# Filler matmuls that keep the tensor engine busy during the prologue, the first Q round trip and the tail of the first attention layer

A Trainium2 kernel in raw Bass, reviewed for correctness before it was run.

## The reference

~~~python
import numpy as np
import jax
import jax.numpy as jnp
def _softmax(x, axis=-1):
    return jax.nn.softmax(x, axis=axis)
def _gelu(x):
    return jax.nn.gelu(x, approximate=True)
def _silu(x):
    return jax.nn.silu(x)
def _sigmoid(x):
    return jax.nn.sigmoid(x)
def _layernorm(x, axis=-1, eps=1e-05):
    m = jnp.mean(x, axis=axis, keepdims=True)
    v = jnp.var(x, axis=axis, keepdims=True)
    return (x - m) / jnp.sqrt(v + eps)
def _scatter_add(tgt, idx, src, axis=0):
    return tgt.at[idx].add(src)
def _segment_sum(src, seg, n):
    return jax.ops.segment_sum(src, seg, n)
kernel_name = 'mk_flamingo_gated_d2_seqx_r8_8f7188'
def setup_inputs(seed: int=0):
    np.random.seed(seed)
    _w = jnp.asarray
    def _rec_inputs():
        import jax
        import jax.numpy as jnp
        _rk = jax.random.key(seed)
        x = 7.22e-05 + 1 * jax.random.normal(jax.random.fold_in(_rk, 1), (16, 128, 128), jnp.float32)
        _lenS = 128 - jax.random.randint(jax.random.fold_in(_rk, 7), (16,), 0, max(1, 128 // 4) + 1, jnp.int32)
        _lenS2 = 120 - jax.random.randint(jax.random.fold_in(_rk, 8), (16,), 0, max(1, 120 // 4) + 1, jnp.int32)
        _ctx_1024P = jax.random.normal(jax.random.fold_in(_rk, 11), (16, 16, 128), jnp.float32)
        _ctx_1024c = jax.random.dirichlet(jax.random.fold_in(_rk, 511), 0.3 * jnp.ones((16,), jnp.float32), (16, 120))
        _ctx_1024t = jnp.einsum('bsk,bkd->bsd', _ctx_1024c, _ctx_1024P)
        _ctx_1024t = _ctx_1024t * jax.lax.rsqrt(jnp.mean(jnp.square(_ctx_1024t)) + 1e-12) * 0.953939
        ctx_1024 = 4.13588e-05 + 0.999923 * (_ctx_1024t + 0.3 * jax.random.normal(jax.random.fold_in(_rk, 611), (16, 120, 128), jnp.float32))
        _validS = jnp.arange(128)[None, :] < _lenS[:, None]
        _validS2 = jnp.arange(120)[None, :] < _lenS2[:, None]
        _causal = jnp.tril(jnp.ones((128, 128), dtype=bool))
        mask_Bx1xSxS2_bk1 = jnp.broadcast_to(_validS2[:, None, None, :], (16, 1, 128, 120))
        _g = jax.random.normal(jax.random.fold_in(_rk, 9001), (2, 2), jnp.float32)
        _g = jnp.sign(_g) * jnp.maximum(jnp.abs(_g), 1.0) + (_g == 0) * 1.0
        g_xattn = _g[0]
        g_ffn = _g[1]
        return (x, ctx_1024, mask_Bx1xSxS2_bk1, g_xattn, g_ffn)
    x, ctx_1024, mask_Bx1xSxS2_bk1, g_xattn, g_ffn = _rec_inputs()
    def _L0_xattn_setup():
        import jax, jax.numpy as jnp
        import numpy as np
        B, S, D, H = (4, 256, 128, 16)
        HD = D // H
        key = jax.random.key(seed)
        ks = jax.random.split(key, 12)
        scale = 1.0 / np.sqrt(D)
        inp = {'queries': jax.random.normal(ks[0], (B, S, D), jnp.float32), 'keys': jax.random.normal(ks[1], (B, S, D), jnp.float32), 'values': jax.random.normal(ks[2], (B, S, D), jnp.float32), 'mask': jax.random.randint(ks[3], (B, 1, S, S), 0, 2).astype(bool), 'Wq': jax.random.normal(ks[4], (D, D), jnp.float32) * scale, 'bq': jnp.zeros((D,), jnp.float32), 'Wk': jax.random.normal(ks[5], (D, D), jnp.float32) * scale, 'bk': jnp.zeros((D,), jnp.float32), 'Wv': jax.random.normal(ks[6], (D, D), jnp.float32) * scale, 'bv': jnp.zeros((D,), jnp.float32), 'Wo': jax.random.normal(ks[7], (D, D), jnp.float32) * scale, 'bo': jnp.zeros((D,), jnp.float32)}
        return inp
    _L0_xattn_all = _L0_xattn_setup()
    _L0_xattn_in = {k: v for k, v in _L0_xattn_all.items() if k in ('Wq', 'bq', 'Wk', 'bk', 'Wv', 'bv', 'Wo', 'bo')}
    del _L0_xattn_all
    def _L0_ffn_setup():
        import jax, jax.numpy as jnp
        import numpy as np
        B, S, D, E, H, K = (4, 256, 128, 8, 64, 2)
        key = jax.random.key(seed)
        ks = jax.random.split(key, 11)
        sc = 0.02
        return {'x': jax.random.normal(ks[0], (B, S, D), dtype=jnp.float32), 'gate_W': jax.random.normal(ks[1], (D, E), dtype=jnp.float32) * sc, 'W1': jax.random.normal(ks[2], (E, D, H), dtype=jnp.float32) * sc, 'b1': jnp.zeros((E, H), dtype=jnp.float32), 'W2': jax.random.normal(ks[3], (E, H, D), dtype=jnp.float32) * sc, 'b2': jnp.zeros((E, D), dtype=jnp.float32), 'Ws1': jax.random.normal(ks[4], (D, H), dtype=jnp.float32) * sc, 'bs1': jnp.zeros((H,), dtype=jnp.float32), 'Ws2': jax.random.normal(ks[5], (H, D), dtype=jnp.float32) * sc, 'bs2': jnp.zeros((D,), dtype=jnp.float32), 'route_scale': jnp.ones((), dtype=jnp.float32)}
    _L0_ffn_all = _L0_ffn_setup()
    _L0_ffn_in = {k: v for k, v in _L0_ffn_all.items() if k in ('gate_W', 'W1', 'b1', 'W2', 'b2', 'Ws1', 'bs1', 'Ws2', 'bs2', 'route_scale')}
    del _L0_ffn_all
    def _L1_xattn_setup():
        import jax, jax.numpy as jnp
        import numpy as np
        MODEL_DIM = 128
        HEADS = 16
        HEAD_DIM = MODEL_DIM // HEADS
        OUT_DIM = 128
        B, S = (2, 256)
        def _split_heads(x):
            b, s, _ = x.shape
            return x.reshape(b, s, HEADS, HEAD_DIM).transpose(0, 2, 1, 3)
        key = jax.random.key(seed)
        ks = jax.random.split(key, 10)
        scale = 1.0 / np.sqrt(MODEL_DIM)
        return {'query': jax.random.normal(ks[0], (B, S, MODEL_DIM), dtype=jnp.float32), 'bank': jax.random.normal(ks[1], (B, S, MODEL_DIM), dtype=jnp.float32), 'Wq': jax.random.normal(ks[2], (MODEL_DIM, MODEL_DIM), dtype=jnp.float32) * scale, 'bq': jnp.zeros((MODEL_DIM,), dtype=jnp.float32), 'Wk': jax.random.normal(ks[3], (MODEL_DIM, MODEL_DIM), dtype=jnp.float32) * scale, 'bk': jnp.zeros((MODEL_DIM,), dtype=jnp.float32), 'Wv': jax.random.normal(ks[4], (MODEL_DIM, MODEL_DIM), dtype=jnp.float32) * scale, 'bv': jnp.zeros((MODEL_DIM,), dtype=jnp.float32), 'Wo': jax.random.normal(ks[5], (OUT_DIM, MODEL_DIM), dtype=jnp.float32) * scale, 'bo': jnp.zeros((OUT_DIM,), dtype=jnp.float32)}
    _L1_xattn_all = _L1_xattn_setup()
    _L1_xattn_in = {k: v for k, v in _L1_xattn_all.items() if k in ('Wq', 'bq', 'Wk', 'bk', 'Wv', 'bv', 'Wo', 'bo')}
    del _L1_xattn_all
    def _L1_ffn_setup():
        import jax, jax.numpy as jnp
        import numpy as np
        DIM = 128
        def _reference_tuple_inner(x, W_r, W_k, W_v, mu_r, mu_k):
            B, T, C = x.shape
            x_prev = jnp.concatenate([jnp.zeros((B, 1, C), x.dtype), x[:, :-1, :]], axis=1)
            xr = mu_r * x + (1.0 - mu_r) * x_prev
            xk = mu_k * x + (1.0 - mu_k) * x_prev
            r = jax.nn.sigmoid(jnp.einsum('btc,dc->btd', xr, W_r))
            k = jnp.einsum('btc,dc->btd', xk, W_k)
            k_act = jnp.square(jax.nn.relu(k))
            out = r * jnp.einsum('btc,dc->btd', k_act, W_v)
            new_state = x[:, -1, :]
            return (out, new_state)
        key = jax.random.key(seed)
        ks = jax.random.split(key, 6)
        B, T, C = (8, 256, DIM)
        x = jax.random.normal(ks[0], (B, T, C), dtype=jnp.float32)
        s = 1.0 / np.sqrt(C)
        W_r = jax.random.uniform(ks[1], (C, C), jnp.float32, -s, s)
        W_k = jax.random.uniform(ks[2], (C, C), jnp.float32, -s, s)
        W_v = jax.random.uniform(ks[3], (C, C), jnp.float32, -s, s)
        mu_r = jax.random.uniform(ks[4], (C,), jnp.float32)
        mu_k = jax.random.uniform(ks[5], (C,), jnp.float32)
        return {'x': x, 'W_r': W_r, 'W_k': W_k, 'W_v': W_v, 'mu_r': mu_r, 'mu_k': mu_k}
    _L1_ffn_all = _L1_ffn_setup()
    _L1_ffn_in = {k: v for k, v in _L1_ffn_all.items() if k in ('W_r', 'W_k', 'W_v', 'mu_r', 'mu_k')}
    del _L1_ffn_all
    return {'x': x, 'ctx_1024': ctx_1024, 'mask_Bx1xSxS2_bk1': mask_Bx1xSxS2_bk1, 'g_xattn': g_xattn, 'g_ffn': g_ffn, 'L0_xattn_Wq': _L0_xattn_in['Wq'], 'L0_xattn_bq': _L0_xattn_in['bq'], 'L0_xattn_Wk': _L0_xattn_in['Wk'], 'L0_xattn_bk': _L0_xattn_in['bk'], 'L0_xattn_Wv': _L0_xattn_in['Wv'], 'L0_xattn_bv': _L0_xattn_in['bv'], 'L0_xattn_Wo': _L0_xattn_in['Wo'], 'L0_xattn_bo': _L0_xattn_in['bo'], 'L0_ffn_gate_W': _L0_ffn_in['gate_W'], 'L0_ffn_W1': _L0_ffn_in['W1'], 'L0_ffn_b1': _L0_ffn_in['b1'], 'L0_ffn_W2': _L0_ffn_in['W2'], 'L0_ffn_b2': _L0_ffn_in['b2'], 'L0_ffn_Ws1': _L0_ffn_in['Ws1'], 'L0_ffn_bs1': _L0_ffn_in['bs1'], 'L0_ffn_Ws2': _L0_ffn_in['Ws2'], 'L0_ffn_bs2': _L0_ffn_in['bs2'], 'L0_ffn_route_scale': _L0_ffn_in['route_scale'], 'L1_xattn_Wq': _L1_xattn_in['Wq'], 'L1_xattn_bq': _L1_xattn_in['bq'], 'L1_xattn_Wk': _L1_xattn_in['Wk'], 'L1_xattn_bk': _L1_xattn_in['bk'], 'L1_xattn_Wv': _L1_xattn_in['Wv'], 'L1_xattn_bv': _L1_xattn_in['bv'], 'L1_xattn_Wo': _L1_xattn_in['Wo'], 'L1_xattn_bo': _L1_xattn_in['bo'], 'L1_ffn_W_r': _L1_ffn_in['W_r'], 'L1_ffn_W_k': _L1_ffn_in['W_k'], 'L1_ffn_W_v': _L1_ffn_in['W_v'], 'L1_ffn_mu_r': _L1_ffn_in['mu_r'], 'L1_ffn_mu_k': _L1_ffn_in['mu_k']}
def reference(x, ctx_1024, mask_Bx1xSxS2_bk1, g_xattn, g_ffn, L0_xattn_Wq, L0_xattn_bq, L0_xattn_Wk, L0_xattn_bk, L0_xattn_Wv, L0_xattn_bv, L0_xattn_Wo, L0_xattn_bo, L0_ffn_gate_W, L0_ffn_W1, L0_ffn_b1, L0_ffn_W2, L0_ffn_b2, L0_ffn_Ws1, L0_ffn_bs1, L0_ffn_Ws2, L0_ffn_bs2, L0_ffn_route_scale, L1_xattn_Wq, L1_xattn_bq, L1_xattn_Wk, L1_xattn_bk, L1_xattn_Wv, L1_xattn_bv, L1_xattn_Wo, L1_xattn_bo, L1_ffn_W_r, L1_ffn_W_k, L1_ffn_W_v, L1_ffn_mu_r, L1_ffn_mu_k):
    import jax
    import jax.numpy as jnp
    def _L0_xattn_ref(queries, keys, values, mask, Wq, bq, Wk, bk, Wv, bv, Wo, bo):
        import jax, jax.numpy as jnp
        import numpy as np
        B, S, D, H = (4, 256, 128, 16)
        HD = D // H
        b, sq, d = queries.shape
        def split_heads(x):
            return x.reshape(b, x.shape[1], H, HD).transpose(0, 2, 1, 3)
        q = split_heads(queries @ Wq + bq)
        k = split_heads(keys @ Wk + bk)
        v = split_heads(values @ Wv + bv)
        scores = jnp.einsum('bhqd,bhkd->bhqk', q, k) / jnp.sqrt(jnp.float32(HD))
        scores = jnp.where(mask, jnp.float32(-1000000000000000.0), scores)
        attn = jax.nn.softmax(scores, axis=-1)
        ctx = jnp.einsum('bhqk,bhkd->bhqd', attn, v)
        ctx = ctx.transpose(0, 2, 1, 3).reshape(b, sq, d)
        return ctx @ Wo + bo
    def _L0_ffn_ref(x, gate_W, W1, b1, W2, b2, Ws1, bs1, Ws2, bs2, route_scale):
        import jax, jax.numpy as jnp
        import numpy as np
        B, S, D, E, H, K = (4, 256, 128, 8, 64, 2)
        scores = jax.nn.sigmoid(x @ gate_W) * route_scale
        topk_scores, topk_idx = jax.lax.top_k(scores, K)
        topk_w = topk_scores / topk_scores.sum(-1, keepdims=True)
        onehot = jax.nn.one_hot(topk_idx, E, dtype=x.dtype)
        gate_full = jnp.einsum('bsk,bske->bse', topk_w, onehot)
        h = jax.nn.gelu(jnp.einsum('bsd,edh->bseh', x, W1) + b1, approximate=False)
        y = jnp.einsum('bseh,ehd->bsed', h, W2) + b2
        expert_out = jnp.einsum('bse,bsed->bsd', gate_full, y)
        shared = jax.nn.gelu(x @ Ws1 + bs1, approximate=False) @ Ws2 + bs2
        return expert_out + shared
    def _L1_xattn_ref(query, bank, Wq, bq, Wk, bk, Wv, bv, Wo, bo):
        import jax, jax.numpy as jnp
        import numpy as np
        MODEL_DIM = 128
        HEADS = 16
        HEAD_DIM = MODEL_DIM // HEADS
        OUT_DIM = 128
        B, S = (2, 256)
        def _split_heads(x):
            b, s, _ = x.shape
            return x.reshape(b, s, HEADS, HEAD_DIM).transpose(0, 2, 1, 3)
        q = _split_heads(query @ Wq.T + bq)
        k = _split_heads(bank @ Wk.T + bk)
        v = _split_heads(bank @ Wv.T + bv)
        score_scale = jnp.sqrt(jnp.float32(HEAD_DIM))
        scores = jnp.einsum('bhqd,bhkd->bhqk', q / score_scale, k)
        attn = jax.nn.softmax(scores, axis=-1)
        ctx = jnp.einsum('bhqk,bhkd->bhqd', attn, v)
        b, h, sq, hd = ctx.shape
        ctx = ctx.transpose(0, 2, 1, 3).reshape(b, sq, MODEL_DIM)
        return ctx @ Wo.T + bo
    def _L1_ffn_ref(x, W_r, W_k, W_v, mu_r, mu_k):
        import jax, jax.numpy as jnp
        import numpy as np
        DIM = 128
        def _reference_tuple_inner(x, W_r, W_k, W_v, mu_r, mu_k):
            B, T, C = x.shape
            x_prev = jnp.concatenate([jnp.zeros((B, 1, C), x.dtype), x[:, :-1, :]], axis=1)
            xr = mu_r * x + (1.0 - mu_r) * x_prev
            xk = mu_k * x + (1.0 - mu_k) * x_prev
            r = jax.nn.sigmoid(jnp.einsum('btc,dc->btd', xr, W_r))
            k = jnp.einsum('btc,dc->btd', xk, W_k)
            k_act = jnp.square(jax.nn.relu(k))
            out = r * jnp.einsum('btc,dc->btd', k_act, W_v)
            new_state = x[:, -1, :]
            return (out, new_state)
        return _reference_tuple_inner(x, W_r, W_k, W_v, mu_r, mu_k)[0]
    x = x + jnp.tanh(g_xattn[0]) * _L0_xattn_ref(_layernorm(x, axis=-1), ctx_1024, ctx_1024, mask_Bx1xSxS2_bk1, L0_xattn_Wq, L0_xattn_bq, L0_xattn_Wk, L0_xattn_bk, L0_xattn_Wv, L0_xattn_bv, L0_xattn_Wo, L0_xattn_bo)
    x = x + jnp.tanh(g_ffn[0]) * _L0_ffn_ref(_layernorm(x, axis=-1), L0_ffn_gate_W, L0_ffn_W1, L0_ffn_b1, L0_ffn_W2, L0_ffn_b2, L0_ffn_Ws1, L0_ffn_bs1, L0_ffn_Ws2, L0_ffn_bs2, L0_ffn_route_scale)
    x = x + jnp.tanh(g_xattn[1]) * _L1_xattn_ref(_layernorm(x, axis=-1), ctx_1024, L1_xattn_Wq, L1_xattn_bq, L1_xattn_Wk, L1_xattn_bk, L1_xattn_Wv, L1_xattn_bv, L1_xattn_Wo, L1_xattn_bo)
    x = x + jnp.tanh(g_ffn[1]) * _L1_ffn_ref(_layernorm(x, axis=-1), L1_ffn_W_r, L1_ffn_W_k, L1_ffn_W_v, L1_ffn_mu_r, L1_ffn_mu_k)
    return x
_drawn_inputs = setup_inputs
def setup_inputs(seed=0):
    import zlib
    import numpy as np
    out = dict(_drawn_inputs(seed))
    spreads = {'g_ffn': (-1.0, 0.6),
     'L0_xattn_bq': (0.0, 0.365),
     'L0_xattn_bk': (0.0, 0.8),
     'L0_xattn_bv': (0.0, 0.1),
     'L0_xattn_bo': (0.0, 0.1),
     'L0_ffn_b1': (0.0, 0.8),
     'L0_ffn_b2': (0.0, 0.1),
     'L0_ffn_bs1': (0.0, 0.8),
     'L0_ffn_bs2': (0.0, 0.1),
     'L1_xattn_bq': (0.0, 0.441),
     'L1_xattn_bk': (0.0, 0.8),
     'L1_xattn_bv': (0.0, 0.1),
     'L1_xattn_bo': (0.0, 0.1)}
    factors = {'L0_ffn_W1': 6.899,
     'L0_ffn_W2': 6.217,
     'L0_ffn_Ws1': 4.812,
     'L0_ffn_Ws2': 4.361,
     'L1_ffn_W_r': 3.769,
     'L1_ffn_mu_r': 8.0}
    for name, (base, spread) in spreads.items():
        noise = np.random.default_rng([zlib.crc32(name.encode()), seed]).standard_normal(out[name].shape)
        drawn = base * np.exp(spread * noise) if base else spread * noise
        out[name] = jnp.asarray(drawn.astype(out[name].dtype))
    for name, factor in factors.items():
        out[name] = (out[name] * factor).astype(out[name].dtype)
    return out
~~~

## The kernel before

This version passed the check below.

Parts that the change does not touch are left out, as marked.

~~~python
import concourse.bass as bass
from concourse import mybir
from contextlib import ExitStack
F32 = mybir.dt.float32
BF16 = mybir.dt.bfloat16
U8 = mybir.dt.uint8
ALU = mybir.AluOpType
ACT = mybir.ActivationFunctionType
AX = mybir.AxisListType
B, S, SK, D = 16, 128, 120, 128
H, HD = 16, 8
E, HID = 8, 64
PARTS = 3
STACK = PARTS * PARTS * HD
ROWS = STACK + PARTS
VW = 32
NG, GB = 4, 4
GT, GK = GB * S, GB * SK
UNITS, UH = 4, 4
LAYERS = 2
MASKED = -float(2 ** 50)
EPS = 1e-5
SCALE = float(HD) ** -0.5
K_STEPS, Q_STEPS, V_STEP, TURN_STEP = (1, 4, 5), (5, 6, 8), 10, 3
LAG = 10
NBLK = E * HID // 128
def gated_blocks(nc, x, ctxT, mask, wts, w2sh, bcols, brows, gates, ident, identh, negidh, sel, rank, onesrows, out):
    ctx = ExitStack()
    with ctx:
        def sb(name, shape, dt=F32):
            return ctx.enter_context(nc.sbuf_tensor(name, shape, dt))
        def sem(name):
            return ctx.enter_context(nc.semaphore(name))
        X = sb("X", [S, B, D])
        CT = sb("CT", [D, B * SK])
        WT = sb("WT", [128, 21 * 128])
        W2S = sb("W2S", [HID + E + 1, 128])
        BC = sb("BC", [128, 13])
        BR = sb("BR", [128, LAYERS, 128])
        GA = sb("GA", [128, 5])
        TG = sb("TG", [128, 4])
        IDF = sb("IDF", [128, 128])
        IDH = sb("IDH", [128, 128], BF16)
        NEG = sb("NEG", [128, 128], BF16)
        SEL = sb("SEL", [128, NBLK * 128], BF16)
        RANK = sb("RANK", [128, B, E])
        MU8 = sb("MU8", [S, B, SK], U8)
        MB = sb("MB", [S, B, SK], BF16)
        tgbo = sb("tgbo", [128, LAYERS, 128])
        epsT = sb("epsT", [128, GB])
        warm = sb("warm", [128, GB])
        powT = sb("powT", [128, GB])
        st6 = sb("st6", [S, GB, 6])
        mv = sb("mv", [S, GB, 2])
        ve = sb("ve", [S, GB])
        rstd = sb("rstd", [S, GB])
        xn = sb("xn", [S, GB, D])
        xnT = sb("xnT", [D, GT])
        qp = sb("qp", [128, PARTS, GT], BF16)
        kp = sb("kp", [128, PARTS, GK], BF16)
        QS = [sb(f"QS{i}", [ROWS, 2, H, GT // 2], BF16) for i in range(2)]
        KS = [sb(f"KS{i}", [ROWS, 2, H, GK // 2], BF16) for i in range(2)]
        VS = [sb(f"VS{i}", [SK, GB, H, VW]) for i in range(3)]
        nmx = [sb(f"nmx{i}", [S, H]) for i in range(2)]
        nmr = sb("nmr", [S, H])
        nmp = [sb(f"nmp{i}", [S, PARTS, H], BF16) for i in range(2)]
        nmT = [sb(f"nmT{i}", [PARTS * H, S], BF16) for i in range(2)]
        P = [sb(f"P{i}", [SK, H, S]) for i in range(2)]
        cx = [sb(f"cx{i}", [128, UNITS * S]) for i in range(2)]
        rec = sb("rec", [S, H])
        cn = [sb(f"cn{i}", [S, D]) for i in range(2)]
        cT = [sb(f"cT{i}", [D, S]) for i in range(2)]
        XT4 = sb("XT4", [D, NG, GT])
        FF = sb("FF", [128, 10, GT])
        hT = FF[:, 0:NBLK, :]
        hs = FF[:, NBLK:2 * NBLK, :]
        h5 = [FF[0:HID + E + 1, 2 * NBLK + i, :] for i in range(2)]
        sc = sb("sc", [S, B, E])
        m1 = sb("m1", [S, B])
        m2 = sb("m2", [S, B])
        eq = sb("eq", [S, B, E])
        mw = sb("mw", [S, B])
        oh1 = sb("oh1", [S, B, E])
        oh2 = sb("oh2", [S, B, E])
        s2 = sb("s2", [S, B, E])
        den = sb("den", [S, B])
        gr = sb("gr", [S, B, E])
        gp = sb("gp", [S, B, PARTS, E], BF16)
        gx = sb("gx", [S, B, HID + E + 1])
        gpT = sb("gpT", [128, GT], BF16)
        xsh = sb("xsh", [D, B, S + 1])
        feature = lambda i: FF[:, i, :].rearrange("p (b s) -> p b s", s=S)
        xd = feature(0)
        xr = [feature(1), feature(2)]
        xk = [feature(3), feature(4)]
        rs = feature(5)
        kre = FF[:, 6, :]
        ksq = FF[:, 7, :]
        yv = [feature(8), feature(9)]
        bank = [ctx.enter_context(nc.psum_tensor(f"bank{i}", [128, 512], F32)) for i in range(8)]
        qparts = nc.dram_tensor("qparts", [2, 2, PARTS, HD, H, GT // 2], BF16).ap()
        kparts = nc.dram_tensor("kparts", [2, 2, PARTS, HD, H, GK // 2], BF16).ap()
        def W(i, n=128):
            return WT[:, i * 128:i * 128 + n]
        WQ, WK, WV, WO = [0, 4], [1, 5], [2, 6], [3, 7]
        W1, WSH, WGATE, W2, WR, WKK, WVV = 8, 12, 13, 14, 18, 19, 20
        x_in = [sem(f"x_in{i}") for i in range(NG)]
        w_in = sem("w_in"); w_in1 = sem("w_in1"); c_in2 = sem("c_in2"); w_in2 = sem("w_in2"); w_in3 = sem("w_in3"); c_in = sem("c_in"); m_in = sem("m_in")
        ones_in = sem("ones_in")
        tg_ok = sem("tg_ok"); mb_ok = sem("mb_ok")
        pool_c = sem("pool_c")
        dve_c = sem("dve_c")
        ln_var = sem("ln_var"); ln_rstd = sem("ln_rstd"); xn_ok = sem("xn_ok"); xb_ok = sem("xb_ok")
        xt_done = sem("xt_done"); xt_evac = sem("xt_evac")
        q_done = sem("q_done"); q_evac = sem("q_evac")
        q_st = sem("q_st"); q_ld = [[sem(f"q_ld{i}{f}") for f in range(2)] for i in range(2)]
        k_done = sem("k_done"); k_evac = sem("k_evac")
        k_st = sem("k_st"); k_ld = [[sem(f"k_ld{i}{f}") for f in range(2)] for i in range(2)]
        v_done = sem("v_done"); v_evac = sem("v_evac"); bo_done = sem("bo_done"); bo_ok = sem("bo_ok")
        qm_done = sem("qm_done"); max_done = sem("max_done"); nm_ok = sem("nm_ok")
        nt_done = sem("nt_done"); nt_evac = sem("nt_evac"); m_ld = [sem("m_ld0"), sem("m_ld1")]
        km_done = sem("km_done"); exp_done = sem("exp_done")
        pv_done = sem("pv_done"); cx_ok = sem("cx_ok"); cb_done = sem("cb_done"); cn_ok = sem("cn_ok"); ct_done = sem("ct_done"); ct_evac = sem("ct_evac")
        op_done = sem("op_done"); xa_ok = sem("xa_ok")
        lg_done = sem("lg_done"); lg_evac = sem("lg_evac"); g_ok = sem("g_ok"); gt_done = sem("gt_done"); gt_evac = sem("gt_evac")
        h_done = sem("h_done"); h_act = sem("h_act"); gb_done = sem("gb_done"); hs_ok = sem("hs_ok")
        y_done = sem("y_done"); xf_ok = sem("xf_ok")
        xd_ok = sem("xd_ok"); xr_ok = sem("xr_ok"); xk_ok = sem("xk_ok")
        r_done = sem("r_done"); r_act = sem("r_act"); kk_done = sem("kk_done"); kr_ok = sem("kr_ok"); ks_ok = sem("ks_ok")
        vv_done = sem("vv_done"); y_ok = sem("y_ok"); xo_ok = sem("xo_ok"); o_out = sem("o_out")
        block = ctx.enter_context(nc.Block())
        def bseq(Bi):
            return Bi % B, Bi // GB, Bi % GB
        NB = LAYERS * B
        KVB = bank[6]
        QB = bank[7]
        FILL = B + 3
        KR = [(0, 1), (2, 3)]
        def prep_at(L, s):
            g, p = divmod(s + 5, GB)
            G = L * NG + g
            return (G, p) if g <= NG and G < LAYERS * NG else (None, None)
        def ffn_norm_at(s):
            g, r = divmod(s - 10, GB)
            return g if s >= 10 and r == 0 and g < NG - 1 else None
        def ffn_turn_at(s):
            return NG - 2 if s == B + 3 else ffn_norm_at(s) if s < B else None
        LN_ORDER = [(0, 0), (0, 1), (0, 2), (0, 3), (1, 0), (1, 1), (1, 2), (1, 3),
                    (2, 0), (2, 1), (2, 2), (2, 3), (3, 0), (3, 1), (3, 2), (3, 3)]
        def ln_no(phase, g):
            return LN_ORDER.index((phase, g))
        @block.sync
        def _(sp):
            def x_load(g):
                sp.dma_start(X[:, GB * g:GB * g + GB, :], x[GB * g:GB * g + GB, :, :].rearrange("b s d -> s b d")).then_inc(x_in[g], 16)
            x_load(0)
# ... lines 157 to 193 left out
            def q_store(G):
                sp.wait_ge(q_evac, PARTS * (G + 1))
                if G >= 2:
                    for f in range(2):
                        sp.wait_ge(q_ld[G % 2][f], 16 * PARTS * (G // 2))
                for p in range(PARTS):
                    sp.dma_start(qparts[G % 2, :, p].rearrange("f d h t -> (d h) f t"), qp[:, p, :].rearrange("r (f t) -> r f t", f=2)).then_inc(q_st, 16)
            def q_load(G, f, Bi=None):
                sp.wait_ge(q_st, 16 * PARTS * (G + 1))
                if G >= 2:
                    sp.wait_ge(km_done, (GB * (G - 2) + 2 * (f + 1)) * UNITS)
                n = PARTS * HD
                for a in range(PARTS):
                    if Bi is not None:
                        sp.wait_ge(qm_done, Bi * UNITS + a + 1)
                    sp.dma_start(QS[G % 2][a * n:(a + 1) * n, f, :, :],
                                 qparts[G % 2, f, a].rearrange("d h t -> d (h t)").unsqueeze(1).broadcast_to([HD, PARTS, H * GT // 2])).then_inc(q_ld[G % 2][f], 16)
            k_store(0)
            k_load(0, 0)
# ... lines 213 to 243 left out
        def _(po):
# ... lines 245 to 255 left out
            def bias_on_x(G):
                L, g = G // NG, G % NG
                po.wait_ge(xn_ok, ln_no(2 * L, g) + 1)
                po.wait_ge(bo_ok, L + 1)
                xg = X[:, GB * g:GB * g + GB, :]
                po.tensor_tensor(xg, xg, tgbo[:, L, :].unsqueeze(1).broadcast_to([S, GB, D]), ALU.add).then_inc(xb_ok, 1)
# ... lines 262 to 308 left out
        def _(v):
# ... lines 310 to 347 left out
            def row_max(Bi, r):
                U = Bi * UNITS + r
# ... lines 350 to 352 left out
                ins = nc.vector.tensor_reduce(nmx[Bi % 2][:, UH * r:UH * r + UH],
                                              bank[U % 2][:, 0:UH * SK].rearrange("p (h k) -> p h k", k=SK),
                                              AX.X, ALU.max, negate=True)
                ins.then_inc(max_done, 1)
            def parts_and_normalise(Bi, Bn):
# ... lines 358 to 373 left out
                    pv = bank[4][:, :].rearrange("p (h c) -> p h c", c=VW)
                if a:
                    v.wait_ge(dve_c, first)
                    second = mark(nc.vector.tensor_tensor(nmr[:, :], nmx[i][:, :], nmp[i][:, 0, :], ALU.subtract))
                if c:
                    total = mark(nc.vector.reciprocal(rec[:, :], pv[:, :, HD]))
                if a:
                    v.wait_ge(dve_c, second)
                    third = mark(nc.vector.tensor_copy(nmp[i][:, 1, :], nmr[:, :]))
                if c:
                    v.wait_ge(dve_c, total)
                    nc.vector.tensor_tensor(cn[Bn % 2][:, :].rearrange("p (h d) -> p h d", d=HD), pv[:, :, 0:HD],
                                            rec[:, :].unsqueeze(2).broadcast_to([S, H, HD]), ALU.mult).then_inc(cn_ok, 1)
                if a:
                    v.wait_ge(dve_c, third)
                    nc.vector.tensor_tensor(nmp[i][:, 2, :], nmr[:, :], nmp[i][:, 1, :], ALU.subtract).then_inc(nm_ok, 1)
            def add_attention(Bi):
                b, G, k = bseq(Bi)
                v.wait_ge(op_done, Bi + 1)
                if k == 0:
                    v.wait_ge(xb_ok, G + 1)
                nc.vector.scalar_tensor_tensor(X[:, b, :], bank[5][:, 0:128], TG[:, 2 * (Bi // B):2 * (Bi // B) + 1],
                                               X[:, b, :], ALU.mult, ALU.add).then_inc(xa_ok, 1)
            def bias_row(L):
                v.wait_ge(bo_done, LAYERS)
                v.wait_ge(w_in1, 64)
                v.wait_ge(tg_ok, 1)
                link(nc.vector.tensor_tensor(tgbo[:, L, :], bank[4][:, 128 * L:128 * L + 128], BR[:, L, :], ALU.add))
                nc.vector.tensor_scalar(tgbo[:, L, :], tgbo[:, L, :], TG[:, 2 * L:2 * L + 1], None, ALU.mult).then_inc(bo_ok, 1)
            def last_k(G):
                v.wait_ge(k_done, PARTS * (G + 1))
                L = G // NG
                nc.vector.tensor_scalar(kp[:, PARTS - 1, :], KVB[:, 0:GK], BC[:, 2 * L + 1:2 * L + 2], None, ALU.add).then_inc(k_evac, 1)
            def last_q(G):
                v.wait_ge(q_done, PARTS * (G + 1))
                L = G // NG
                nc.vector.tensor_scalar(qp[:, PARTS - 1, :], QB[:, :], BC[:, 2 * L:2 * L + 1], None, ALU.add).then_inc(q_evac, 1)
            ln(0, 0)
            ln_apply(0, 0)
            v.wait_ge(w_in, 64)
            last_k(0)
            v.wait_ge(m_in, 16)
            nc.vector.tensor_scalar(MB[:, :, :], MU8[:, :, :], MASKED, None, ALU.mult).then_inc(mb_ok, 1)
            last_q(0)
            ln(0, 1)
            ln_apply(0, 1)
            def moe_top(lo, hi):
                v.wait_ge(lg_evac, hi // GB)
                if lo == 0:
                    v.wait_ge(w_in2, 80)
                c = sc[:, lo:hi, :]
                link(nc.vector.tensor_scalar(c, c, 1.0, None, ALU.add))
                link(nc.vector.reciprocal(c, c))
                link(nc.vector.tensor_scalar(c, c, GA[:, 4:5], None, ALU.mult))
                best(sc, m1, oh1, lo, hi)
                link(nc.vector.scalar_tensor_tensor(s2[:, lo:hi, :], oh1[:, lo:hi, :], -1e30, c, ALU.mult, ALU.add))
            def wide(x, lo, hi):
                return x[:, lo:hi].unsqueeze(2).broadcast_to([S, hi - lo, E])
            def best(src, m, oh, lo, hi):
                e = eq[:, lo:hi, :]
                link(nc.vector.tensor_reduce(m[:, lo:hi], src[:, lo:hi, :], AX.X, ALU.max))
                link(nc.vector.tensor_tensor(e, src[:, lo:hi, :], wide(m, lo, hi), ALU.is_equal))
                link(nc.vector.tensor_tensor(e, e, RANK[:, lo:hi, :], ALU.mult))
                link(nc.vector.tensor_reduce(mw[:, lo:hi], e, AX.X, ALU.max))
                link(nc.vector.tensor_tensor(oh[:, lo:hi, :], e, wide(mw, lo, hi), ALU.is_equal))
            def moe_gate(lo, hi):
                if lo == 0:
                    v.wait_ge(pool_c, 8)
                n = slice(lo, hi)
                best(s2, m2, oh2, lo, hi)
                link(nc.vector.tensor_tensor(den[:, n], m1[:, n], m2[:, n], ALU.add))
                link(nc.vector.reciprocal(den[:, n], den[:, n]))
                for m, oh in ((m1, oh1), (m2, oh2)):
                    link(nc.vector.tensor_tensor(m[:, n], m[:, n], den[:, n], ALU.mult))
                    link(nc.vector.tensor_tensor(oh[:, n, :], oh[:, n, :], wide(m, lo, hi), ALU.mult))
# ... lines 449 to 495 left out
            for L in range(LAYERS):
                for s in range(B + 6):
# ... lines 498 to 503 left out
                    for r in range(UNITS):
                        u = UNITS * p + r if G is not None else None
                        if u == K_STEPS[2] + 1:
                            last_k(G)
                        if u == Q_STEPS[2] + 1 and G != NG:
# ... lines 509 to 579 left out
        def _(a):
# ... lines 581 to 591 left out
            def first_q_store():
                a.wait_ge(q_evac, PARTS)
                for p in range(PARTS):
                    a.dma_start(qparts[0, :, p].rearrange("f d h t -> (d h) f t"), qp[:, p, :].rearrange("r (f t) -> r f t", f=2)).then_inc(q_st, 16)
            def first_q_load(f):
                a.wait_ge(q_st, 16 * PARTS)
                n = PARTS * HD
                for p in range(PARTS):
                    a.dma_start(QS[0][p * n:(p + 1) * n, f, :, :],
                                qparts[0, f, p].rearrange("d h t -> d (h t)").unsqueeze(1).broadcast_to([HD, PARTS, H * GT // 2])).then_inc(q_ld[0][f], 16)
            def xt_copy(phase, g):
                n = ln_no(phase, g)
                a.wait_ge(xt_done, n + 1)
                src = (KVB if phase == 3 or phase == 1 and g < NG - 1 else QB)[:, :]
                if phase == 1:
                    nc.scalar.activation(XT4[:, g, :], src, ACT.Copy).then_inc(xt_evac, 1)
# ... lines 608 to 611 left out
            def q_part(G, p):
                a.wait_ge(q_done, PARTS * G + p + 1)
                if G >= 1 and p == 0:
                    a.wait_ge(q_st, 16 * PARTS * G)
                L = G // NG
                nc.scalar.activation(qp[:, p, :], QB[:, :], ACT.Identity, bias=BC[:, 2 * L:2 * L + 1]).then_inc(q_evac, 1)
            def k_part(G, p):
                a.wait_ge(k_done, PARTS * G + p + 1)
                if G >= 1 and p == 0:
                    a.wait_ge(k_st, 16 * PARTS * G)
                L = G // NG
                nc.scalar.activation(kp[:, p, :], KVB[:, 0:GK], ACT.Identity, bias=BC[:, 2 * L + 1:2 * L + 2]).then_inc(k_evac, 1)
            def v_copy(G):
                a.wait_ge(v_done, G + 1)
                if G >= 3:
                    a.wait_ge(pv_done, GB * (G - 2))
                nc.scalar.activation(VS[G % 3][:, :, :, 0:HD],
                                     KVB[0:SK, :].rearrange("p (b h d) -> p b h d", h=H, d=HD), ACT.Copy).then_inc(v_evac, 1)
            def nt_copy(Bi):
                a.wait_ge(nt_done, Bi + 1)
# ... lines 632 to 634 left out
            def exps(Bi, r):
                U = Bi * UNITS + r
# ... lines 637 to 652 left out
            def prep(G, u):
                for p in range(PARTS - 1):
                    if u == K_STEPS[p] + 1:
                        k_part(G, p)
                    if u == Q_STEPS[p] + 1 and G != NG:
# ... lines 658 to 673 left out
            def logit_exp(g):
                a.wait_ge(lg_done, g + 1)
                nc.scalar.activation(sc[:, GB * g:GB * g + GB, :], (KVB if g < NG - 1 else QB)[:, 0:GB * E].rearrange("p (b e) -> p b e", e=E),
                                     ACT.Exp, scale=-1.0).then_inc(lg_evac, 1)
            def gt_copy(g):
# ... lines 679 to 700 left out
            def r_sig(g):
                a.wait_ge(r_done, g + 1)
                if g >= 1:
                    a.wait_ge(y_ok, g)
                nc.scalar.activation(rs, QB[:, :].rearrange("p (b d) -> p b d", d=D), ACT.Sigmoid).then_inc(r_act, 1)
            for L in range(LAYERS):
                for u in range(UNITS):
                    prep(L * NG + 1, u)
                for s in range(B + 6):
                    G, p = prep_at(L, s)
                    for r in range(UNITS):
# ... lines 712 to 721 left out
                        U = UNITS * s + r - LAG
# ... lines 723 to 735 left out
                        k_relu(s - FILL + 1)
                    if L == 1 and s in (FILL - 1, FILL + 1):
                        r_sig((s - FILL + 1) // 2)
                if L == 0:
                    gt_copy(0)
                    for k in range(2, NBLK + 1):
                        gelu(0, k)
                    for g in range(NG):
                        if g == NG - 1:
                            nc.scalar.activation(warm[:, :], epsT[:, :], ACT.Exp)
                        if g + 1 < NG:
                            for k in range(NBLK + 1):
                                gelu(g + 1, k)
                                if g == 0 and k == 2:
                                    xt_copy(1, NG - 1)
                                if g == 2 and k == 1:
                                    xt_copy(2, 0)
                                if g == 2 and k in (2, 3):
                                    q_part(NG, k - 2)
                        if g == 0:
                            logit_exp(NG - 1)
                        if g + 1 < NG:
                            gt_copy(g + 1)
                else:
                    k_relu(NG - 2)
                    xt_copy(3, NG - 1)
                    r_sig(NG - 2)
                    k_relu(NG - 1)
                    r_sig(NG - 1)
        @block.tensor
        def _(pe):
            mm = nc.tensor.matmul
            kv_reader = [None]
            q_reader = [None]
            def bank_read(reader):
                if reader[0]:
                    pe.wait_ge(*reader[0])
            def k_proj(G, p):
                L, g = G // NG, G % NG
                if p == 0:
                    bank_read(kv_reader)
                    mm(KVB[:, 0:GK], W(WK[L]), CT[:, g * GK:(g + 1) * GK], start=True, stop=True).then_inc(k_done, 1)
                    kv_reader[0] = (k_evac, PARTS * (G + 1))
                else:
                    pe.wait_ge(k_evac, PARTS * G + p)
                    mm(KVB[:, 0:GK], NEG[:, :], kp[:, p - 1, :], start=False, stop=True, skip_group_check=True).then_inc(k_done, 1)
            def turn(phase, g):
                n = ln_no(phase, g)
                o, reader = (KVB, kv_reader) if phase == 3 or phase == 1 and g < NG - 1 else (QB, q_reader)
                bank_read(reader)
                pe.wait_ge(xn_ok, n + 1)
                for i in range(GB):
                    last = nc.tensor.transpose(o[:, i * S:(i + 1) * S], xn[:, i, :], IDF[:, :])
                last.then_inc(xt_done, 1)
                reader[0] = (xt_evac, n + 1)
            def q_proj(G, p):
                L, g = G // NG, G % NG
                if p == 0:
                    bank_read(q_reader)
                    mm(QB[:, :], W(WQ[L]), xnT[:, :], start=True, stop=True).then_inc(q_done, 1)
                    q_reader[0] = (q_evac, PARTS * (G + 1))
                else:
                    pe.wait_ge(q_evac, PARTS * G + p)
                    mm(QB[:, :], NEG[:, :], qp[:, p - 1, :], start=False, stop=True, skip_group_check=True).then_inc(q_done, 1)
            def v_proj(G):
                L, g = G // NG, G % NG
                bank_read(kv_reader)
                for i in range(GB):
                    c = (g * GB + i) * SK
                    last = mm(KVB[0:SK, i * D:(i + 1) * D], CT[:, c:c + SK], W(WV[L]), start=True, stop=True)
                last.then_inc(v_done, 1)
                kv_reader[0] = (v_evac, G + 1)
            def bias_product(L):
                mm(bank[4][:, 128 * L:128 * L + 128], BC[:, 11 + L:12 + L].broadcast_to([128, 128]), W(WO[L]), start=True, stop=True).then_inc(bo_done, 1)
            def scores_q(Bi, r):
                b, G, k = bseq(Bi)
                U = Bi * UNITS + r
# ... lines 813 to 815 left out
                if r == 0 and k % 2 == 0:
                    pe.wait_ge(q_ld[G % 2][k // 2], 16 * PARTS * (G // 2 + 1))
                    pe.wait_ge(k_ld[G % 2][k // 2], 16 * PARTS * (G // 2 + 1))
                masked = Bi < B
                if masked:
                    mm(o[:, 0:UH * SK].rearrange("p (h k) -> p h k", k=SK), IDH[:, :],
                       MB[:, b, :].unsqueeze(1).broadcast_to([S, UH, SK]), start=True, stop=False, skip_group_check=True)
                for j in range(UH):
                    h = UH * r + j
                    last = mm(o[:, j * SK:(j + 1) * SK], QS[G % 2][0:STACK, k // 2, h, (k % 2) * S:(k % 2 + 1) * S],
                              KS[G % 2][0:STACK, k // 2, h, (k % 2) * SK:(k % 2 + 1) * SK], start=not masked, stop=True, skip_group_check=True)
                last.then_inc(qm_done, 1)
            def scores_k(Bi, r):
                b, G, k = bseq(Bi)
                U = Bi * UNITS + r
# ... lines 831 to 836 left out
                if masked:
                    mm(o[0:SK, :].rearrange("p (h s) -> p h s", s=S), MB[:, b, :],
                       IDH[:, :].unsqueeze(1).broadcast_to([S, UH, S]), start=True, stop=False, skip_group_check=True)
                for j in range(UH):
                    h = UH * r + j
                    last = mm(o[0:SK, j * S:(j + 1) * S], KS[G % 2][0:ROWS, k // 2, h, (k % 2) * SK:(k % 2 + 1) * SK],
                              QS[G % 2][0:ROWS, k // 2, h, (k % 2) * S:(k % 2 + 1) * S], start=not masked, stop=True, skip_group_check=True)
                last.then_inc(km_done, 1)
            def turn_max(Bi):
# ... lines 846 to 854 left out
            def values(Bi):
# ... lines 856 to 859 left out
                else:
                    pe.wait_ge(bo_ok, LAYERS)
                if k == 0:
                    pe.wait_ge(v_evac, G + 1)
                for r in range(UNITS):
                    for j in range(UH):
                        h = UH * r + j
                        last = mm(bank[4][VW * j:VW * (j + 1), r * S:(r + 1) * S], VS[G % 3][:, k, h, :], P[Bi % 2][:, h, :],
                                  start=True, stop=True, skip_group_check=True)
                last.then_inc(pv_done, 1)
            def turn_back(Bi):
# ... lines 871 to 880 left out
            def out_proj(Bi):
                pe.wait_ge(ct_evac, Bi + 1)
                mm(bank[5][:, 0:128], cT[Bi % 2][:, :], W(WO[Bi // B]), start=True, stop=True).then_inc(op_done, 1)
            def prep(G, u):
                if u in K_STEPS:
                    k_proj(G, K_STEPS.index(u))
                if u == TURN_STEP and G != NG:
                    turn(2 * (G // NG), G % NG)
# ... lines 889 to 892 left out
            def hidden(g, k):
# ... lines 894 to 896 left out
                if k < NBLK:
                    mm(bank[j % 2][:, :], W(W1 + k), XT4[:, g, :], start=True, stop=True).then_inc(h_done, 1)
                else:
                    mm(bank[j % 2][:, :], W(WSH), XT4[:, g, :], start=True, stop=True).then_inc(h_done, 1)
            def turn_gates(g):
                pe.wait_ge(g_ok, g // 2 + 1)
                if g >= 1:
                    pe.wait_ge(gt_evac, g)
                else:
                    pe.wait_ge(xa_ok, B)
                    bank_read(kv_reader)
                for i in range(GB):
                    nc.tensor.transpose(bank[5][:, :].bitcast(BF16)[0:PARTS * E, 512 + i * S:512 + (i + 1) * S],
# ... lines 910 to 913 left out
            def logits(g):
                o, reader = (KVB, kv_reader) if g < NG - 1 else (QB, q_reader)
                bank_read(reader)
                for i in range(GB):
                    last = mm(o[:, i * E:(i + 1) * E], XT4[:, g, i * S:(i + 1) * S], W(WGATE, E), start=True, stop=True)
                last.then_inc(lg_done, 1)
                reader[0] = (lg_evac, g + 1)
            def gate_rows(g, k):
# ... lines 922 to 924 left out
                if i >= 2:
                    pe.wait_ge(hs_ok, i - 1)
                mm(bank[2 + i % 2][:, :], SEL[:, k * 128:(k + 1) * 128], gpT[:, :], start=True, stop=True).then_inc(gb_done, 1)
            def moe_out(g, i):
                if i == 0:
                    pe.wait_ge(hs_ok, (g + 1) * NBLK)
                    pe.wait_ge(h_act, (g + 1) * (NBLK + 1))
                    if g == 0:
                        pe.wait_ge(cn_ok, B)
                    else:
                        pe.wait_ge(xf_ok, g)
                for k in range(NBLK + 1):
                    lhs = hs[:, k, i * S:(i + 1) * S] if k < NBLK else h5[g % 2][:, i * S:(i + 1) * S]
                    rhs = W(W2 + k) if k < NBLK else W2S[:, :]
                    last = mm(bank[4][:, i * D:(i + 1) * D], lhs, rhs, start=(k == 0), stop=(k == NBLK))
                if i == GB - 1:
                    last.then_inc(y_done, 1)
            def kr_mix(g):
                pe.wait_ge(xk_ok, g + 1)
                if g == 0:
                    pe.wait_ge(max_done, NB * UNITS)
                if g == 1:
                    pe.wait_ge(exp_done, NB * UNITS)
                if g >= 2:
                    pe.wait_ge(ks_ok, g - 1)
                mm(bank[KR[g % 2][0]][:, :], W(WKK), xk[g % 2].rearrange("p b s -> p (b s)"), start=True, stop=True).then_inc(kk_done, 1)
                pe.wait_ge(xr_ok, g + 1)
                if g >= 1:
                    pe.wait_ge(r_act, g)
                for i in range(GB):
                    last = mm(QB[:, i * D:(i + 1) * D], xr[g % 2][:, i, :], W(WR), start=True, stop=True)
                last.then_inc(r_done, 1)
                q_reader[0] = (r_act, g + 1)
            def v_mix(g):
                pe.wait_ge(ks_ok, g + 1)
                if g >= 2:
                    pe.wait_ge(y_ok, g - 1)
                for i in range(GB):
                    last = mm(bank[KR[g % 2][1]][:, i * D:(i + 1) * D], ksq[:, i * S:(i + 1) * S], W(WVV), start=True, stop=True)
                last.then_inc(vv_done, 1)
            pe.wait_ge(w_in, 64)
            pe.wait_ge(c_in, 16)
            k_proj(0, 0)
            turn(0, 0)
            k_proj(0, 1)
            q_proj(0, 0)
            k_proj(0, 2)
            q_proj(0, 1)
            q_proj(0, 2)
            pe.wait_ge(w_in1, 64)
            v_proj(0)
            pe.wait_ge(c_in2, 16)
            pe.wait_ge(pool_c, 10)
            pe.wait_ge(mb_ok, 1)
            pe.wait_ge(ones_in, 32)
            for L in range(LAYERS):
                for u in range(UNITS):
                    prep(L * NG + 1, u)
                for s in range(B + 6):
                    G, p = prep_at(L, s)
                    for r in range(UNITS):
                        if s < B:
                            scores_q(L * B + s, r)
                        if r == (2 if s > 1 else 0) and 1 <= s < B + 1:
                            turn_max(L * B + s - 1)
                        U = UNITS * s + r - LAG
                        if 0 <= U < B * UNITS:
                            scores_k(L * B + U // UNITS, U % UNITS)
                        if r == 1 and 6 <= s < B + 3:
                            out_proj(L * B + s - 6)
                        if r == 0 and 4 <= s < B + 4:
                            values(L * B + s - 4)
                        if r == 2 and 4 <= s < B + 4:
                            turn_back(L * B + s - 4)
                        if r == 3 and 5 <= s < B + 4 or r == 0 and s == B + 4:
                            turn_ctx(L * B + s - 5 if r == 3 else L * B + B - 1)
                        if r == 1 and s == B + 4:
                            out_proj(L * B + B - 1)
                        if G is not None:
                            prep(G, UNITS * p + r)
                        if r == 3 and ffn_turn_at(s) is not None:
                            turn(2 * L + 1, ffn_turn_at(s))
                        if L == 0 and r == 0 and ffn_turn_at(s - 1) is not None:
                            logits(ffn_turn_at(s - 1))
                        if L == 1 and s == 0:
                            moe_out(NG - 1, r)
                    if L == 0 and s == 1:
                        pe.wait_ge(w_in3, 16)
                        bias_product(0)
                        bias_product(1)
                    if L == 0 and s == 8:
                        pe.wait_ge(w_in2, 80)
                    if L == 0 and s == B + 1:
                        pe.wait_ge(max_done, B * UNITS)
                        hidden(0, 0)
                        hidden(0, 1)
                    if L == 1 and s == FILL - 1:
                        kr_mix(0)
                    if L == 1 and s == FILL:
                        kr_mix(1)
                    if s in (B + 2, B + 3):
                        out_proj(L * B + s - 5)
                    if L == 1 and s == FILL:
                        v_mix(0)
                if L == 0:
                    pe.wait_ge(exp_done, B * UNITS)
                    turn_gates(0)
                    for k in range(2, NBLK + 1):
                        hidden(0, k)
                    for g in range(NG - 1):
                        for k in range(NBLK + 1):
                            if k < NBLK and (g, k) != (2, 0):
                                gate_rows(g, k)
                            hidden(g + 1, k)
                            if (g, k) == (2, 0):
                                gate_rows(g, k)
                            if g == 0 and k == 2:
                                turn(1, NG - 1)
                            if g == 2 and k == 1:
                                turn(2, 0)
                            if g == 2 and k >= 2:
                                q_proj(NG, k - 2)
# ... lines 1047 to 1066 left out
def kernel(**inputs):
# ... lines 1068 to 1115 left out
    for name, v in arrays.items():
        v = np.ascontiguousarray(v)
        named[f"in_{name}"] = v
        args.append(nc.dram_tensor(f"in_{name}", v.shape, mb.dt.from_np(v.dtype), kind="ExternalInput").ap())
    out = nc.dram_tensor("out_0", (B, S, D), mb.dt.float32, kind="ExternalOutput").ap()
# ... lines 1121 to 1124 left out
~~~

## The change

The tensor engine's clock drops when it sits idle, so the change fills known waiting gaps with dummy bf16 matmuls on a constant tile `idle`. Their results land in `QB`, the Q bank, at moments when it holds nothing live. `keep_warm(n)` waits for the memset of `idle` and for the last reader of `QB`. It is called at kernel start, after the first Q store, between arrivals of the first Q load, and in the last steps of layer 0's attention loop.

~~~diff
--- before.py
+++ after.py
@@ -49,8 +49,9 @@
         tgbo = sb("tgbo", [128, LAYERS, 128])
         epsT = sb("epsT", [128, GB])
         warm = sb("warm", [128, GB])
         powT = sb("powT", [128, GB])
+        idle = sb("idle", [128, 512], BF16)
         st6 = sb("st6", [S, GB, 6])
         mv = sb("mv", [S, GB, 2])
         ve = sb("ve", [S, GB])
         rstd = sb("rstd", [S, GB])
@@ -115,9 +116,9 @@
         q_done = sem("q_done"); q_evac = sem("q_evac")
         q_st = sem("q_st"); q_ld = [[sem(f"q_ld{i}{f}") for f in range(2)] for i in range(2)]
         k_done = sem("k_done"); k_evac = sem("k_evac")
         k_st = sem("k_st"); k_ld = [[sem(f"k_ld{i}{f}") for f in range(2)] for i in range(2)]
-        v_done = sem("v_done"); v_evac = sem("v_evac"); bo_done = sem("bo_done"); bo_ok = sem("bo_ok")
+        v_done = sem("v_done"); v_evac = sem("v_evac"); bo_done = sem("bo_done"); bo_ok = sem("bo_ok"); idle_ok = sem("idle_ok")
         qm_done = sem("qm_done"); max_done = sem("max_done"); nm_ok = sem("nm_ok")
         nt_done = sem("nt_done"); nt_evac = sem("nt_evac"); m_ld = [sem("m_ld0"), sem("m_ld1")]
         km_done = sem("km_done"); exp_done = sem("exp_done")
         pv_done = sem("pv_done"); cx_ok = sem("cx_ok"); cb_done = sem("cb_done"); cn_ok = sem("cn_ok"); ct_done = sem("ct_done"); ct_evac = sem("ct_evac")
@@ -407,8 +408,9 @@
             def last_q(G):
                 v.wait_ge(q_done, PARTS * (G + 1))
                 L = G // NG
                 nc.vector.tensor_scalar(qp[:, PARTS - 1, :], QB[:, :], BC[:, 2 * L:2 * L + 1], None, ALU.add).then_inc(q_evac, 1)
+            nc.vector.memset(idle[:, :], 1.0).then_inc(idle_ok, 1)
             ln(0, 0)
             ln_apply(0, 0)
             v.wait_ge(w_in, 64)
             last_k(0)
@@ -769,8 +771,13 @@
             q_reader = [None]
             def bank_read(reader):
                 if reader[0]:
                     pe.wait_ge(*reader[0])
+            def keep_warm(n):
+                pe.wait_ge(idle_ok, 1)
+                bank_read(q_reader)
+                for i in range(n):
+                    mm(QB[:, :], idle[:, 0:128], idle[:, :], start=True, stop=True)
             def k_proj(G, p):
                 L, g = G // NG, G % NG
                 if p == 0:
                     bank_read(kv_reader)
@@ -961,8 +968,9 @@
                     pe.wait_ge(y_ok, g - 1)
                 for i in range(GB):
                     last = mm(bank[KR[g % 2][1]][:, i * D:(i + 1) * D], ksq[:, i * S:(i + 1) * S], W(WVV), start=True, stop=True)
                 last.then_inc(vv_done, 1)
+            keep_warm(12)
             pe.wait_ge(w_in, 64)
             pe.wait_ge(c_in, 16)
             k_proj(0, 0)
             turn(0, 0)
@@ -979,8 +987,16 @@
             pe.wait_ge(ones_in, 32)
             for L in range(LAYERS):
                 for u in range(UNITS):
                     prep(L * NG + 1, u)
+                    if L == 0 and u == K_STEPS[0]:
+                        pe.wait_ge(q_st, 16 * PARTS)
+                        keep_warm(12)
+                if L == 0:
+                    for p in range(1, PARTS):
+                        pe.wait_ge(q_ld[0][0], 16 * p)
+                        bank_read(q_reader)
+                        keep_warm(10)
                 for s in range(B + 6):
                     G, p = prep_at(L, s)
                     for r in range(UNITS):
                         if s < B:
@@ -1005,8 +1021,10 @@
                         if r == 3 and ffn_turn_at(s) is not None:
                             turn(2 * L + 1, ffn_turn_at(s))
                         if L == 0 and r == 0 and ffn_turn_at(s - 1) is not None:
                             logits(ffn_turn_at(s - 1))
+                        if L == 0 and B + 2 <= s <= B + 4:
+                            keep_warm(2)
                         if L == 1 and s == 0:
                             moe_out(NG - 1, r)
                     if L == 0 and s == 1:
                         pe.wait_ge(w_in3, 16)
~~~

## The check

The check is the build for the chip, then a run in the instruction-level simulator with its race detector on. The run must end, and the outputs must be finite and agree with the reference within bounds. The ways it can end:

A. it passes
B. a data race: two accesses to the same memory (SBUF, PSUM or DRAM) that nothing orders, a PSUM bank conflict among them
C. a semaphore race: a wait that different increments can meet, or an increment or clear that is not ordered with a wait and can change what the wait sees
D. deadlock or hang: instructions wait on each other for ever, whether the build finds the cycle, the simulator stops, or the run times out
E. NaN or inf turns up in an output or on the way
F. wrong values: finite, but they differ from the reference by more than the check allows
G. a read of memory that was never written or still holds another tile's data, or an access out of bounds
H. the build refuses the kernel: no space, an operand or instruction that the hardware rules do not allow, or a check of the builder such as low-precision accumulation
I. the chip stops the program with an error

## The review, before the run

**`idle`.** VectorE writes it once: `nc.vector.memset(idle[:, :], 1.0).then_inc(idle_ok, 1)`. Every `keep_warm` starts with `pe.wait_ge(idle_ok, 1)`. One increment meets one threshold, and nothing rewrites the tile. Safe.

**`QB` at kernel start.** `q_reader` is None and nobody has read the bank. The next writer, `turn(0, 0)`, is on the same engine. Its reader waits for `xt_done`, which a later PE instruction raises. Safe.

**`QB` after `u == K_STEPS[0]` (u = 1).** `q_proj(0, 0)` left `q_reader = (q_evac, 3)`. This covers ScalarE's two copies and VectorE's `last_q(0)`. The three-step accumulation is finished, so `start=True` destroys no open group. Safe.

**`QB` after the prep loop.** `turn(0, 1)` at u = 3 set `q_reader = (xt_evac, 2)`. The filler therefore waits until `xnT` has been copied out. `q_proj(1, 0)` comes at u = 5 and reads `xnT`, not the bank. Safe.

**`QB` at s = 18..20 of layer 0.** The last Q projection, G = 3, ends at u = 8, which is s = 9, leaving `(q_evac, 12)`. Turns and logits for g < 3 use `KVB`. `turn(1, 3)` comes after the loop. Safe.

**Shapes and space.** The product is 128x128 by 128x512 in bf16 into one fp32 bank, which is legal. SBUF use adds up to about 207,000 bytes per partition, against roughly 212,992 usable.

**Deadlock.** `first_q_store` needs only `q_evac` 3, which PE has fed before its new wait on `q_st`. `first_q_load(0)` needs only `q_st` 48, and the scores at s = 0 already required it. `xt_copy(0, 1)` belongs to ScalarE's prep around u = 4, where no score work precedes it. Some ScalarE lines are not shown, so a small doubt remains.

**`pe.wait_ge(q_st, 16 * PARTS)`.** Three stores add 16 each and the wait asks for all 48. The next group's stores need `q_evac` 6, which PE feeds only after this wait. Safe.

**`pe.wait_ge(q_ld[0][0], 16 * p)` for p = 1, 2.** This place deserves the least trust. `first_q_load` issues three DMAs back to back, each with `.then_inc(q_ld[0][f], 16)`, and nothing is waited on between them. The full count is 48, but the new waits ask for 16 and 32.

The Trainium skill's page "DMA: Bandwidth & Descriptors" says up to 16 engines raise a DMA's count independently. It adds that completion is not FIFO per issuing engine, and that two DMAs in flight on one semaphore can fill each other's counts. So 16 may be the first load, the second, or a mixture such as 6 + 5 + 5. The same holds for 32. The threshold identifies no particular set of increments.

No data hangs on these two waits. The fillers read only `idle`, and `scores_q` still waits for 48 before touching `QS`. The values would come out right. A detector that demands each wait be met by a determined set of increments should still object.

The rest of the visible kernel avoids this pattern. It waits for whole batches (`w_in` 64, `w_in2` 80, `q_st` in multiples of 48) and gives separate semaphores to `x_in[g]`, `w_in1`, `c_in2` and each half of `q_ld`. Those two lines are the only visible partial waits on a batch of concurrent DMAs.

**Numerics.** Filler results are the finite value 128. Each is overwritten by a `start=True` matmul or a transpose before any reader is signalled.

Chances: A 0.18, B 0.03, C 0.72, D 0.03, E 0.005, F 0.01, G 0.005, H 0.015, I 0.005.

Forecast: C

## The result

The version failed with a semaphore race.

~~~text
SemaphoreRace: PE (I-2965) waits for semaphore $125 q_ld00 >= 16, which can be met by Activation (I-2103) (incremented it to 16) and also by Activation (I-2105) (incremented it to 48): on hardware the wait may pass after either.
~~~

## The repair

A later version passed the same check. Against the failing version:

~~~diff
--- before.py
+++ after.py
@@ -986,22 +986,20 @@
             pe.wait_ge(mb_ok, 1)
             pe.wait_ge(ones_in, 32)
             for L in range(LAYERS):
                 for u in range(UNITS):
                     prep(L * NG + 1, u)
                     if L == 0 and u == K_STEPS[0]:
                         pe.wait_ge(q_st, 16 * PARTS)
                         keep_warm(12)
                 if L == 0:
-                    for p in range(1, PARTS):
-                        pe.wait_ge(q_ld[0][0], 16 * p)
-                        bank_read(q_reader)
-                        keep_warm(10)
+                    pe.wait_ge(k_ld[0][0], 16 * PARTS)
+                    keep_warm(14)
                 for s in range(B + 6):
                     G, p = prep_at(L, s)
                     for r in range(UNITS):
                         if s < B:
                             scores_q(L * B + s, r)
                         if r == (2 if s > 1 else 0) and 1 <= s < B + 1:
                             turn_max(L * B + s - 1)
                         U = UNITS * s + r - LAG
                         if 0 <= U < B * UNITS:
~~~

## Why

The fault is in the block added before the layer-0 attention loop:

`for p in range(1, PARTS):`
`pe.wait_ge(q_ld[0][0], 16 * p)`

With `PARTS = 3`, these waits ask for 16 and then 32. For group 0 the semaphore is raised by `first_q_load`, which runs on ScalarE's queue. It waits once, `a.wait_ge(q_st, 16 * PARTS)`, and then issues three DMAs in a plain loop, each ending in `.then_inc(q_ld[0][f], 16)`. Nothing is waited on between them, so all three can be in flight together, and the full count is 48.

A wait for 16 on such a batch names no particular load. Counted in whole loads, whichever lands first brings the count to 16, and any of the three may be that one. The tool reports this: the PE wait for `q_ld00 >= 16` "can be met by Activation (I-2103) (incremented it to 16) and also by Activation (I-2105) (incremented it to 48)". In steps of 16, 16 is the first of three increments in the recorded order and 48 the third. The third is not ordered after the first, so on another run it could be the one that opens the wait.

The older wait in `scores_q`, `pe.wait_ge(q_ld[G % 2][k // 2], 16 * PARTS * (G // 2 + 1))`, asks for 48 at `G = 0`. That needs all three loads, in whatever order they finish, and the version before the change, without the partial waits, passed.

The repair deletes the two partial waits and puts in `pe.wait_ge(k_ld[0][0], 16 * PARTS)`. The body of `k_load` is not printed, but `scores_q` already used the same threshold on that semaphore for group 0 before reading `KS`, so it should be the whole batch. No wait is left in the added code that asks for part of a batch, so the race is removed and not hidden.

The other edits in the hunk do not bear on the message. The extra `bank_read(q_reader)` repeated what `keep_warm` does itself. Going from two calls of `keep_warm(10)` to one `keep_warm(14)` changes only how much filler is issued.

The remaining fillers stayed as they were and the later version passed. These are the start-up call, the one behind `pe.wait_ge(q_st, 16 * PARTS)`, and the tail calls at `B + 2 <= s <= B + 4`. The `q_st` wait is a full count, three stores of 16.

Two other repairs would follow from the same reasoning, both not run: dropping the partial waits with nothing in their place, or giving each of the three loads its own semaphore if arrival-by-arrival pacing is wanted.

The evidence leaves some things open. The message covers only the wait for 16. The wait for 32 has the same defect, since any two of the three loads can meet it, but no report on it is shown. Why the tool names the increments to 16 and 48 and not the one to 32 is not shown either. Nothing shows whether the fillers, before or after the repair, keep the array's clock up.

## On a chip

The wait really is ambiguous on the chip: the Trainium skill's page "DMA: Bandwidth & Descriptors" says the engines of concurrent DMAs sharing a semaphore can fill each other's counts, so 16 may be reached with no load complete. By the code no data would be harmed, because the fillers read only `idle`, write `QB` after its last reader, and `scores_q` still waits for 48 before reading `QS`. What would vary is the moment at which the fillers run, and with it the timing of the work behind them.

## The review in hindsight

The review named the fault and chose the right letter. The deciding step was comparing the threshold with the batch: "The full count is 48, but the new waits ask for 16 and 32", joined to the observation that the three DMAs of `first_q_load` are issued with nothing waited on between them.

It also kept two questions apart. It saw that no data hangs on these waits, and did not take that as a reason for the check to pass.

Its clearance of the full-count `q_st` wait and of `QB` agrees with the later version, which kept those fillers and passed. No real flaw shows in the step that decided it.

## What to carry to other kernels

When a change adds a wait on a semaphore that several DMAs in flight share, compare the threshold with the full count of the batch. Anything less can be met by different loads, and here the check rejected it although nothing read data on the strength of it. Waits added only for pacing or filler work need the same scrutiny as those that guard data.
